# A change to a kernel

A Trainium2 kernel in raw Bass. Each change is traced through the code before it is run; then its result is given, and at the end why.

## The inputs

From the reference program:

~~~python
kernel_name = 'mk_metaformer_d2_conv_nchw128_r2_36a2cf'
~~~

The reference program's inputs, by name, type and shape:

~~~text
x: float32 [4, 64, 128, 128]
L0_conv_s_ll: float32 [64]
L0_conv_s_lh: float32 [64]
L0_conv_s_hl: float32 [64]
L0_conv_s_hh: float32 [64]
L0_conv_w1: float32 [64, 256]
L0_conv_b1: float32 [64]
L0_conv_w2: float32 [256, 64]
L0_conv_b2: float32 [256]
L0_ffn_gate_w: float32 [32, 64]
L0_ffn_gate_b: float32 [32]
L0_ffn_weight1: float32 [32, 65, 256]
L0_ffn_weight2: float32 [32, 257, 64]
L1_conv_w_ud: float32 [64, 64, 9]
L1_conv_w_du: float32 [64, 64, 9]
L1_conv_w_lr: float32 [64, 64, 9]
L1_conv_w_rl: float32 [64, 64, 9]
L1_ffn_router_w: float32 [64, 8]
L1_ffn_router_b: float32 [8]
L1_ffn_expert_w: float32 [8, 64, 64]
L1_ffn_expert_b: float32 [8, 64]
~~~

## The kernel

This version passes the check below. Parts that the changes do not touch are left out, as marked.

~~~python
import numpy as np
import concourse.bass as bass
from concourse import mybir
from contextlib import ExitStack
F32 = mybir.dt.float32
F32R = mybir.dt.float32r
BF16 = mybir.dt.bfloat16
U32 = mybir.dt.uint32
ACT = mybir.ActivationFunctionType
ALU = mybir.AluOpType
AXX = mybir.AxisListType.X
P = 128
B, C, H, W = 4, 64, 128, 128
HP, WP = H // 2, W // 2
JR = 4
N = JR * W
NG = HP // JR
CHUNKS = NG * B
SLOT = B * HP * WP
TOK = HP * W
E0, HID, K0 = 32, 256, 8
# ... lines 22 to 25 left out
PAD = 8
SENTINEL = 2.0
# ... lines 28 to 32 left out
def wait(engine, sem, count):
    if not isinstance(count, int) or count > 0:
        engine.wait_ge(sem, count)
def settle(engine, sem):
    engine.sem_inc(sem, 1)
def pipelined(engine, step, total, unroll, lag, tail=0, head=1):
# ... lines 39 to 49 left out
class Chain:
    def __init__(self, engine, sem, base=0, count=0):
        self.engine, self.sem, self.base, self.count = engine, sem, base, count
    def __call__(self, instruction):
        self.count += 1
        instruction.then_inc(self.sem, 1)
        self.engine.wait_ge(self.sem, self.base + self.count)
def bcast(ap, axis, count):
    out = ap.unsqueeze(axis)
    shape = list(out.shape)
    shape[axis] = count
    return out.to_broadcast(shape)
class Mem:
    def __init__(self, nc, ctx, phase):
        self.nc, self.ctx, self.phase = nc, ctx, phase
    def sb(self, name, shape, dt=F32):
        return self.ctx.enter_context(self.nc.sbuf_tensor(f"{self.phase}_{name}", shape, dt))
    def ps(self, name, shape=(P, 512), dt=F32):
        return self.ctx.enter_context(self.nc.psum_tensor(f"{self.phase}_{name}", list(shape), dt))
# ... lines 69 to 73 left out
def load_mixture(sp, g, a):
    def load(dst, src):
        sp.dma_start(dst, src, allow_slow_non_contiguous=True).then_inc(g.mix_loaded, 16)
# ... lines 77 to 82 left out
class Views:
    def __init__(self, tensor, at):
        self.tensor, self.at = tensor, at
    def take(self, *shape, parts=P):
        n = int(np.prod(shape))
        v = self.tensor[0:parts, self.at:self.at + n]
        self.at += n
        assert self.at <= self.tensor.shape[1]
        if len(shape) == 1:
            return v
        names = "abcde"[:len(shape)]
        sizes = {c: s for c, s in zip(names, shape)}
        return v.rearrange(f"p ({' '.join(names)}) -> p {' '.join(names)}", **sizes)
def setup_block0(nc, g, a):
    with ExitStack() as ctx:
# ... lines 98 to 103 left out
        sg = m.sb("sg", [P, 1])
# ... lines 105 to 109 left out
        psB = m.ps("psB")
        loaded, ident_ready, const_ready = m.sem("loaded"), m.sem("ident"), m.sem("const")
        turned, gate_blocks, gate_centred = m.sem("turned"), m.sem("gblk"), m.sem("gcen")
        rec_ready, rec_turned, exp_ready, chain, done = (
            m.sem("rec"), m.sem("recT"), m.sem("es"), m.sem("chain"), m.sem("done"))
        g.setup_sems = [loaded, ident_ready, const_ready, turned, gate_blocks, gate_centred, rec_ready, rec_turned,
                        exp_ready, chain, done]
        NL = 2 * 8 + 1 + 4 + 1
        with nc.Block() as block:
            @block.sync
            def _(sp):
                def load(dst, src):
                    sp.dma_start(dst, src, allow_slow_non_contiguous=True).then_inc(loaded, 16)
                for h in range(2):
                    part = slice(h * C, h * C + C)
                    load(w1n[:, :, h], a["w1"].rearrange("o (j c) -> o j c", j=4))
                    load(gwn[:, h], a["gate_w"])
                    load(w2n[part, :, 0:C], a["w2"].rearrange("(j c) o -> c j o", j=4))
                    load(w2n[part, :, C:C + 1], a["b2"].rearrange("(j c o) -> c j o", j=4, o=1))
                    for j, s in enumerate(("s_ll", "s_lh", "s_hl", "s_hh")):
                        load(s4[part, j:j + 1], a[s].rearrange("(c o) -> c o", o=1))
                load(g.b1[0:C], a["b1"].rearrange("(c o) -> c o", o=1))
                for q in range(4):
                    load(g.gate_b[q * E0:q * E0 + E0, :], a["gate_b"].rearrange("(e o) -> e o", o=1))
                load(g.w2bias, a["weight2"][:, HID:HID + 1, :].rearrange("e h o -> e (h o)"))
                sp.wait_ge(loaded, 16 * NL)
            @block.gpsimd
            def _(pool):
                pool.memset(g.ident, 0.0).then_inc(ident_ready, 1)
                pool.wait_ge(ident_ready, 1)
                pool.affine_select(out=g.ident, in_=g.ident, compare_op=ALU.not_equal, fill=1.0,
                                   base=0, pattern=[[-1, P]], channel_multiplier=1).then_inc(ident_ready, 1)
            @block.vector
            def _(dve):
                link = Chain(dve, chain)
                link(dve.memset(g.J[:], 0.0))
                dve.memset(g.J[0:C, 0:C], 1.0 / C)
                dve.memset(g.J[C:P, C:P], 1.0 / C)
                dve.memset(g.eps[:, 0:1], EPS_C)
                dve.memset(g.eps[:, 1:2], EPS_T)
                dve.memset(gtb[:], 0.0)
# ... lines 151 to 158 stand in the diff
                link(dve.scalar_tensor_tensor(tmp[:, 1], w2n[:, 3], sg[:], w2n[:, 2], ALU.mult, ALU.add))
                dve.tensor_tensor(tmp[:, 2], tmp[:, 0], tmp[:, 1], ALU.add)
                link(dve.tensor_tensor(tmp[:, 3], tmp[:, 0], tmp[:, 1], ALU.subtract))
                dve.tensor_scalar(g.b2c[:], tmp[:, 2:4, C], 0.5, None, ALU.mult)
                dve.tensor_scalar(bcomb[:], bcast(tmp[:, 2:4, 0:C], 2, 2), 0.5, None, ALU.mult).then_inc(rec_ready, 1)
                dve.wait_ge(turned, 1)
                for h in range(2):
                    last = dve.tensor_copy(gtb[h * C:h * C + C, h * E0:h * E0 + E0],
                                           psG[h * C:h * C + C, 0:E0])
                last.then_inc(gate_blocks, 1)
                dve.wait_ge(exp_ready, 1)
                link(dve.tensor_scalar(es[:], es[:], 0.5, None, ALU.mult))
                dve.tensor_tensor(es[:, 1:2], es[:, 1:2], sg[:], ALU.mult)
                link(dve.tensor_tensor(es[:, 3:4], es[:, 3:4], sg[:], ALU.mult))
                T = psT[:, 0:4 * C].rearrange("p (j o) -> p j o", j=4)
                dve.tensor_scalar(tmp[:, 0, 0:C], T[:, 0], es[:, 0:1], None, ALU.mult)
                link(dve.tensor_scalar(tmp[:, 1, 0:C], T[:, 2], es[:, 2:3], None, ALU.mult))
                dve.scalar_tensor_tensor(tmp[:, 2, 0:C], T[:, 1], es[:, 1:2], tmp[:, 0, 0:C], ALU.mult, ALU.add)
                link(dve.scalar_tensor_tensor(tmp[:, 3, 0:C], T[:, 3], es[:, 3:4], tmp[:, 1, 0:C],
                                              ALU.mult, ALU.add))
                dve.tensor_tensor(g.Alow[:, 0], tmp[:, 2, 0:C], tmp[:, 3, 0:C], ALU.add)
                link(dve.tensor_tensor(g.Alow[:, 1], tmp[:, 2, 0:C], tmp[:, 3, 0:C], ALU.subtract))
# ... lines 181 to 183 left out
                link(dve.tensor_copy(g.Gc, psG[:, 256:256 + 2 * E0]))
            @block.scalar
            def _(act):
                act.wait_ge(loaded, 16 * NL)
                act.activation(es[:], s4[:], ACT.Exp).then_inc(exp_ready, 1)
            @block.tensor
            def _(pe):
                pe.wait_ge(ident_ready, 2)
                pe.wait_ge(loaded, 16 * NL)
                for j in range(4):
                    pe.transpose(psT[:, j * C:j * C + C], w1n[:, j].rearrange("o h c -> o (h c)"), g.ident[0:C, 0:C])
                pe.transpose(psG[:, 0:E0], gwn[:].rearrange("e h c -> e (h c)"), g.ident[0:E0, 0:E0]).then_inc(turned, 1)
                pe.wait_ge(rec_ready, 1)
                for v in range(2):
                    last = pe.transpose(psB[:, v * P:v * P + P], bcomb[:, v].rearrange("p r c -> p (r c)"), g.ident)
# ... lines 199 to 203 left out
def wavelet_mixer(nc, g, a):
# ... lines 205 to 207 left out
    with ExitStack() as ctx:
# ... lines 209 to 216 left out
        s.update(zip(("trstd", "glog"), g.scan_sems[1][4:6]))
# ... lines 218 to 228 left out
        with nc.Block() as block:
            @block.sync
            def _(sp):
# ... lines 232 to 254 left out
                for sem in g.setup_sems:
# ... lines 256 to 270 left out
            def _(pe):
# ... lines 272 to 290 left out
                def gate_logits(pair):
                    wait(pe, s["x1"], 2 * pair + 2)
                    wait(pe, s["glog"], pair)
# ... lines 294 to 296 left out
                def token_variance(pair, c):
                    wait(pe, s["tsquared"], 2 * pair + 2)
# ... lines 299 to 335 left out
            def _(act):
# ... lines 337 to 341 left out
                def log_of_variance(c):
                    wait(act, s["var"], c + 1)
                    wait(act, s["normed"], c - 1)
                    act.activation(rr[c % 2], va[:], ACT.Ln, bias=g.eps[:, 0:1]).then_inc(s["lnv"], 1)
                def rstd(c):
                    act.wait_ge(s["lnv"], c + 1)
                    act.activation(rr[c % 2], rr[c % 2], ACT.Exp, scale=-0.5).then_inc(s["rstd"], 1)
                def copy_low(c):
                    wait(act, s["low"], c + 1)
                    wait(act, s["rec"], c - 1)
                    act.activation(lowS[c % 2], tv[:, 0:N // 2], ACT.Identity, bias=g.b1[:]).then_inc(s["low_s"], 1)
                def token_rstd(pair):
                    wait(act, s["tvar"], 2 * pair + 2)
                    wait(act, s["glog"], pair)
                    act.activation(trs, tv[:], ACT.Ln, bias=g.eps[:, 1:2]).then_inc(s["tln"], 1)
                    act.wait_ge(s["tln"], pair + 1)
                    act.activation(trs, trs, ACT.Exp, scale=-0.5).then_inc(s["trstd"], 1)
# ... lines 359 to 376 left out
            def _(pool):
                def low_of_square(c):
                    wait(pool, s["high"], c + 1)
                    pool.tensor_tensor(sq_lo[:], sq[c % 2], sq_hi[:].bitcast(F32), ALU.subtract).then_inc(s["parts"], 1)
                def low_of_x(c):
                    wait(pool, s["xhigh"], c + 1)
                    wait(pool, s["centred"], c - 1)
                    pool.tensor_tensor(xl[c % 2][:], buf(c), xh[c % 2][:].bitcast(F32), ALU.subtract
# ... lines 385 to 393 left out
            def _(dve):
# ... lines 395 to 399 left out
                def add_restored(c):
                    wait(dve, s["rec"], c + 1)
                    xv = buf(c).rearrange("p (q v) -> p v q", v=2)
                    for v in range(2):
                        last = dve.scalar_tensor_tensor(xv[:, v], rec[:, v * (N // 2):(v + 1) * (N // 2)],
                                                        g.b2c[:, v:v + 1], xv[:, v], ALU.add, ALU.add)
# ... lines 406 to 410 left out
                def normalise(c):
                    wait(dve, s["rstd"], c + 1)
                    wait(dve, s["low"], c - 1)
                    dve.tensor_tensor(nn[c % 2], xc[c % 2][:], rr[c % 2], ALU.mult).then_inc(s["normed"], 1)
                def copy_tokens(c):
                    wait(dve, s["tturned"], c + 1)
                    wait(dve, tok_out[c % 4], c // 4 * 16)
                    dve.tensor_copy(ts[c % 4], tt[:]).then_inc(s["tcopied"], 1)
                def scale_logits(pair):
                    k, p = divmod(pair, B // 2)
                    wait(dve, s["trstd"], pair + 1)
# ... lines 422 to 427 stand in the diff
                    if now(c - 3):
                        add_restored(c - 3)
                    if now(c):
                        high_of_square(c)
                    if now(c + 2):
# ... lines 433 to 471 stand in the diff
                for sem in g.scan_sems[1][4:6]:
                    sp.sem_clear(sem)
# ... lines 474 to 496 stand in the diff
                dve.wait_ge(swapped, 1)
                link(dve.tensor_tensor(mg, psw[:, 0:2], mg, ALU.max))
                link(dve.tensor_scalar(nb, mg, g.gate_b[:], -1.0, ALU.add, ALU.mult))
# ... lines 500 to 519 stand in the diff
                dve.tensor_tensor(cmp1, them[0], mine[0], ALU.is_equal)
                link(dve.tensor_tensor(cmp2, them[1], mine[1], ALU.is_lt))
                link(dve.tensor_tensor(cmp1, cmp1, cmp2, ALU.mult))
                link(dve.tensor_tensor(cmp2, them[0], mine[0], ALU.is_gt))
                link(dve.tensor_tensor(cmp1, cmp1, cmp2, ALU.add))
                link(dve.tensor_reduce(cnt, cmp1, AXX, ALU.add))
                dve.tensor_tensor(zt, own[:, :, 16], oth[:, :, 16], ALU.add)
                link(dve.tensor_tensor(chosen, cnt, bcast(thr, 1, 2), ALU.is_lt))
                dve.reciprocal(rz, zt)
                dve.tensor_tensor(lst, chosen, own[:, :, 0:K0], ALU.mult)
# ... lines 530 to 536 stand in the diff
                link(dve.tensor_tensor(xcg, gath, bcast(mean, 3, C), ALU.subtract))
                link(dve.tensor_tensor(sqg, xcg, xcg, ALU.mult))
                link(dve.tensor_reduce(var, sqg, AXX, ALU.add))
                dve.tensor_scalar(var, var, 1.0 / C, None, ALU.mult).then_inc(vln, 1)
                dve.wait_ge(vexp, 2)
                link(dve.tensor_tensor(wgt, wgt, var, ALU.mult))
# ... lines 543 to 567 stand in the diff
                act.wait_ge(biased, 1)
# ... lines 569 to 600 stand in the diff
                    last = pe.matmul(psp[0:C, p * 2 * E0:(p + 1) * 2 * E0], pooled[:, p], sel64,
                                     start=True, stop=True)
# ... lines 603 to 615 stand in the diff
                          start=True, stop=False, skip_group_check=True)
                for e in range(E0):
                    for t in range(2):
                        last = pe.matmul(out[:, e * B:e * B + B], g.W2[:, e, t, :], hT[:, t, e * B:e * B + B],
                                         start=False, stop=(e == E0 - 1 and t == 1), skip_group_check=True)
                last.then_inc(out_r, 1)
                pe.wait_ge(oT_r, 1)
                for p in range(2):
                    last = pe.transpose(pst[:, p * C:p * C + C], oT[0:C, p].rearrange("p b h e -> p (b h e)"),
                                        g.ident[0:C, 0:C])
                last.then_inc(outT_r, 1)
def apply_and_first_scan(nc, g, a):
# ... lines 628 to 632 left out
    with ExitStack() as ctx:
        m = Mem(nc, ctx, "af")
        sq_hi, sq_lo, Jr = [m.sb(f"sqh{i}", [P, N], F32R) for i in range(2)], m.sb("sql", [P, N], F32R), g.Jr
        dl = [m.ps(f"dl{i}") for i in range(2)]
        vv = dl[1]
        xc = [m.ps(f"xc{u}", (P, 2 * N))[:].rearrange("p (h n) -> p h n", h=2)[:, :, 0:N // 2] for u in range(2)]
        ps = [m.ps(f"ps{r}") for r in range(2)]
# ... lines 640 to 642 left out
        s.update(zip(("high", "parts"), g.setup_sems[0:2]))
        Xv = g.X[:].rearrange("p (s n) -> p s n", s=2)
        Xl = g.X[:].rearrange("p (s b j w) -> p s b j w", s=2, b=B, j=HP)
        early = [Xv[:, 1, (b + 1) * HP * WP - N:(b + 1) * HP * WP] for b in range(B)]
        late = [g.E[:, b * N:b * N + N] for b in range(B)]
        inner = slice(2, 2 + 64)
        sq_early = [Xv[:, 0, (b + 1) * HP * WP - N:(b + 1) * HP * WP] for b in range(2)]
        sq_late = [g.E[:, (B + b) * N:(B + b) * N + N] for b in range(2)]
# ... lines 651 to 659 left out
        with nc.Block() as block:
            @block.sync
            def _(sp):
# ... lines 663 to 675 left out
                for b in range(B):
                    sp.wait_ge(x2_out[b], 16 * NG)
            @block.tensor
            def _(pe):
# ... lines 680 to 691 left out
                def delta(n):
                    k, p = divmod(n // 2, 2)
                    at = p * (TOK + PAD) + k * N
# ... lines 695 to 700 left out
                def centre(n):
                    wait(pe, s["x2"], n + 1)
                    wait(pe, s["normed"], n - 1)
                    src = buf(n).rearrange("p (q v) -> p v q", v=2)
                    for h, v in ((0, 0), (1, 1), (0, 1), (1, 0)):
                        rows = slice(h * C, h * C + C)
# ... lines 707 to 731 left out
            def _(act):
# ... lines 733 to 739 left out
                def rstd(n):
                    wait(act, s["var"], n + 1)
                    act.activation(sq(n), vv[:], ACT.Ln, bias=g.eps[:, 0:1]).then_inc(s["lnv"], 1)
                    act.wait_ge(s["lnv"], n + 1)
                    act.activation(sq(n), sq(n), ACT.Exp, scale=-0.5).then_inc(s["rstd"], 1)
# ... lines 745 to 761 left out
            def _(dve):
# ... lines 763 to 767 left out
                def scan_line(n):
# ... lines 769 to 780 left out
                    dve.scalar_tensor_tensor(x, conv, 0.0, x, ALU.max, ALU.add).then_inc(s["full"], 1)
                    split(x, n)
                def add_delta(n):
                    dve.wait_ge(s["delta"], n + 1)
                    dve.wait_ge(xin[n % B], n // B * 16 + 16)
                    dve.tensor_tensor(buf(n), dl[n % 2][:], buf(n), ALU.add).then_inc(s["x2"], 1)
                def norm(n):
                    k, b = divmod(n, B)
                    at = b * HP * WP + k * (JR * WP)
# ... lines 790 to 803 left out
def scan_weights(nc, g, a, passes, in_x):
    with ExitStack() as ctx:
# ... lines 806 to 809 left out
        ident = v.take(P) if in_x else m.sb("id", [P, P])
        loads = 16 * 2 * len(passes)
        psa, psb = ([m.ps(f"{n}{i}") for i in range(2)] for n in ("a", "b"))
        loaded, idr, turned, copied, chain, done, pads = g.weight_sems
        A8 = 8
        def blocks(t, pi):
            Tv = t.rearrange("p (d po c) -> p d po c", d=ND, po=2)
            rows = slice(pi * C, pi * C + C)
# ... lines 818 to 820 left out
        with nc.Block() as block:
# ... lines 822 to 829 left out
            def _(pe):
                pe.wait_ge(loaded, loads)
                pe.wait_ge(idr, 1)
                for n, i in enumerate(passes):
# ... lines 834 to 838 left out
                    last.then_inc(turned, 1)
            @block.scalar
            def _(act):
                for n in range(len(passes)):
                    act.wait_ge(turned, n + 1)
                    wait(act, done, n - 1)
                    act.activation(wf[n % 2][:, 0:A8], psa[n % 2][:].rearrange("p (t c) -> p t c", t=A8), ACT.Copy)
                    act.activation(wf[n % 2][:, A8], psb[n % 2][:, 0:C], ACT.Copy).then_inc(copied, 1)
            @block.vector
            def _(dve):
                link = Chain(dve, chain)
                dve.tensor_tensor(ident[:], g.Cm[:], g.J[:], ALU.add).then_inc(idr, 1)
# ... lines 851 to 854 left out
                for n, i in enumerate(passes):
# ... lines 856 to 869 left out
                    last.then_inc(done, 1)
                dve.wait_ge(pads, 2 if in_x else 3)
                dve.wait_ge(done, len(passes))
def scan_pass(nc, g, a, i):
    vertical, reverse, turn = i < 2, i % 2 == 1, i == 1
    with ExitStack() as ctx:
        m = Mem(nc, ctx, f"s{i}")
        ps = [m.ps(f"ps{r}") for r in range(2)]
        hi_ready, full_ready, lo_ready, conv_done, turned, staged = g.scan_sems[i % 2]
# ... lines 879 to 890 left out
        with nc.Block() as block:
# ... lines 892 to 918 left out
            def _(dve):
# ... lines 920 to 924 left out
                def step(n):
# ... lines 926 to 934 left out
                    if turn:
                        full = g.ybuf[slot][:]
                        wait(dve, turned, n // 2)
# ... lines 938 to 948 left out
            if turn:
                @block.scalar
                def _(act):
                    def pair_of_rows(k):
# ... lines 953 to 958 left out
                        last.then_inc(turned, 1)
# ... lines 960 to 962 left out
            else:
                @block.scalar
                def _(act):
                    stored = turned
                    def fetch(n):
                        wait(act, stored, n - RING)
                        act.activation(xs[n % RING][:], line(*place(n)), ACT.Copy).then_inc(staged, 1)
                    def store(n):
                        act.wait_ge(full_ready, n)
                        act.wait_ge(lo_ready, n + 1)
                        act.activation(line(*place(n)), xs[n % RING][:], ACT.Copy).then_inc(stored, 1)
# ... lines 974 to 979 left out
def top2_mixture(nc, g, a, y_out):
    G2 = 2 * E1
    BLOCKS = 6
    ROWS = BLOCKS * G2
    TILES = N // P
# ... lines 985 to 992 left out
    with ExitStack() as ctx:
# ... lines 994 to 997 left out
        bhi, bias = m.sb("bhi", [ROWS, 2 * C], F32R), m.sb("bias", [ROWS, 2 * C], F32R)
# ... lines 999 to 1028 left out
        def xview(t, i):
            k, u = divmod(t, 2)
            at = (2 * u + i) * HP * WP + k * (JR * WP)
# ... lines 1032 to 1040 left out
        with nc.Block() as block:
# ... lines 1042 to 1081 left out
            def _(pe):
# ... lines 1083 to 1089 left out
                def tiles(t, i):
                    n = 2 * t + i
                    wait(pe, s["xcs"], n + 1)
                    for bank, t0, done, free in order:
# ... lines 1094 to 1096 left out
                        for v in range(2):
                            at = (t0 + v) * P
                            last = pe.matmul(bank[:, v * TW:v * TW + TW], nS[t % 2][i][:, at:at + P], rx[:],
                                             start=True, stop=True)
                        last.then_inc(s[done], 1)
                def turn_gates(t, i, read):
# ... lines 1103 to 1109 left out
                    last.then_inc(s["turned"], 1)
                def broadcast(t, q):
# ... lines 1112 to 1115 left out
                    for h in range(2):
                        at = h * E1 + 2 * ep
                        last = pe.matmul(pg[q % 2][:, h * N:h * N + N], sel[:, at:at + 2].rearrange("p e c -> p (e c)"),
                                         gT[i][:], start=True, stop=True)
                    last.then_inc(s["bcast"], 1)
# ... lines 1121 to 1130 left out
                for t in range(STEPS):
                    near, ex = t - 2, t - 3
# ... lines 1133 to 1152 left out
            def _(act):
# ... lines 1154 to 1160 left out
                def copy_centred(t, i):
# ... lines 1162 to 1165 left out
                    act.activation(nS[t % 2][i][:], bankA[:], ACT.Copy).then_inc(s["xcs"], 1)
                def read_tiles(t, i):
# ... lines 1168 to 1171 left out
                    for bank, t0, done, free in order:
                        wait(act, s[done], n + 1)
                        rows = (i * TILES + t0) * 2
# ... lines 1175 to 1180 left out
                        act.activation(L0[:, rows:rows + 4, :].rearrange("p (t h) e -> p t (h e)", h=2),
                                       tv[:, :, P:TW], ACT.Copy).then_inc(s["logits"], 1)
# ... lines 1183 to 1185 left out
                def rstd(t):
                    act.activation(LV[:], V[:], ACT.Ln, bias=g.eps[:, 1:2], scale=1.0 / C).then_inc(s["lnv"], 1)
                    wait(act, s["gates"], t - 1)
                    act.wait_ge(s["lnv"], t + 1)
                    act.activation(R[t % 2][:], LV[:], ACT.Exp, scale=-0.5).then_inc(s["rstd"], 1)
                def copy_gates(t, i):
                    n = 2 * t + i
                    wait(act, s["turned"], n + 1)
                    wait(act, s["zmm"], (n - 1) * EP)
                    act.activation(gT[i][:], bankB[0:ROWS, :], ACT.Copy).then_inc(s["gcopied"], 1)
                high_part(0, 0)
                for t in range(STEPS):
                    near, ex = t - 2, t - 3
# ... lines 1199 to 1205 left out
                    if now(t - 1):
                        wait(act, s["shifted"], t)
                        act.activation(EX[:], L[:], ACT.Exp).then_inc(s["exp"], 1)
# ... lines 1209 to 1218 left out
            def _(pool):
                def x3(t, i):
                    wait(pool, x2_in[t % 2][i], (t // 2) * 16 + 16)
                    xv = xview(t, i).rearrange("p v (j w) -> p v j w", j=JR)
                    pool.tensor_tensor(xv, natural(x2[t % 2][i][:]), xv, ALU.add).then_inc(s["x3"], 1)
# ... lines 1224 to 1228 left out
                def scale(t):
                    wait(pool, s["rstd"], t + 1)
                    wait(pool, s["logits"], 4 * t + 4)
                    pool.tensor_tensor(L[:], L0[:], over(R[t % 2][:]), ALU.mult).then_inc(s["logits_used"], 1)
# ... lines 1233 to 1235 left out
                def weigh(t):
# ... lines 1237 to 1240 left out
                    pool.tensor_tensor(F1[:], F1[:], EX[:], ALU.mult).then_inc(s["weighed"], 1)
                def split(t):
# ... lines 1243 to 1245 left out
                    wait(pool, s["turned"], 2 * t - 2)
# ... lines 1247 to 1254 left out
                    pool.tensor_tensor(gp[u][:, :, 2], gp[u][:, :, 1].bitcast(F32), none, ALU.add).then_inc(s["gates"], 1)
# ... lines 1256 to 1273 left out
            def _(dve):
# ... lines 1275 to 1297 left out
                def z_of(t, q):
                    i, ep = divmod(q, EP)
                    wait(dve, s["bcast"], t * UNITS + q + 1)
# ... lines 1301 to 1303 left out
                    dve.tensor_tensor(Z[q % 4][:], pg[q % 2][:].rearrange("p (h n) -> p h n", h=2), nd[t % 2][i][:],
                                      ALU.mult).then_inc(s["z"], 1)
# ... lines 1306 to 1312 left out
                def choose(t, n):
# ... lines 1314 to 1321 left out
                    elif n == 1:
                        before(1)
                        dve.tensor_tensor(L[:], L[:], over(m1[:]), ALU.subtract).then_inc(s["shifted"], 1)
# ... lines 1325 to 1377 left out
def metaformer_kernel(nc, a, out):
    g = Shared()
    with ExitStack() as ctx:
        m = Mem(nc, ctx, "g")
        g.x1s = nc.dram_tensor("x1s", [CHUNKS, P, N], F32).ap()
        g.x1tok = nc.dram_tensor("x1tok", [B, HP, W, P], F32).ap()
        g.x2s = nc.dram_tensor("x2s", [CHUNKS, P, N], F32).ap()
        g.Cm, g.Jr = m.sb("Cm", [P, P]), m.sb("J", [P, P], F32R)
        g.J = g.Jr[:].bitcast(F32)
        g.eps = m.sb("eps", [P, 2])
# ... lines 1388 to 1391 left out
        g.scan_sems = [[m.sem(f"{n}{r}") for n in ("hi", "full", "lo", "conv", "turned", "staged")] for r in range(2)]
        g.X = m.sb("X", [P, 2 * SLOT])
        v = Views(g.X, 0)
        g.xr = [v.take(N) for _ in range(XBUFS)]
        g.sq, g.rr, g.nn, g.tsq = ([v.take(N) for _ in range(2)] for _ in range(4))
        g.lowS = [v.take(N // 2) for _ in range(2)]
        g.ts = [v.take(N) for _ in range(4)]
        g.trs = v.take(N)
        v = Views(g.X, 2 * (TOK + PAD))
        g.W1, g.W2 = v.take(E0, HID), v.take(E0, 2, C)
        g.ident, g.Alow, g.Brec, g.Gc = v.take(P), v.take(2, C), v.take(2, P), v.take(2 * E0)
        g.w2bias = v.take(C, parts=E0)
        g.small_at = v.at
# ... lines 1405 to 1410 stand in the diff
            expert_choice(nc, g, a)
            g.Thi, g.Tlo = ({0: me.sb(n, [P, ND * P], F32R)} for n in ("Th", "Tl"))
            g.yh, g.yl = me.sb("yh0", [P, B, 68], F32R), me.sb("yl0", [P, B, 68], F32R)
            scan_weights(nc, g, a, (0,), True)
            apply_and_first_scan(nc, g, a)
        g.wexp, g.bn = m.sb("wexp", [P, E1 // 2, C]), m.sb("bn", [12 * E1, C])
        g.rbias, g.rt = m.sb("rbias", [P, E1]), m.sb("rt", [P, 2 * E1])
        with ExitStack() as mid:
# ... lines 1419 to 1425 left out
        top2_mixture(nc, g, a, out)
_INPUTS = {"x": "x", "s_ll": "L0_conv_s_ll", "s_lh": "L0_conv_s_lh", "s_hl": "L0_conv_s_hl",
           "s_hh": "L0_conv_s_hh", "w1": "L0_conv_w1", "b1": "L0_conv_b1", "w2": "L0_conv_w2",
           "b2": "L0_conv_b2", "gate_w": "L0_ffn_gate_w", "gate_b": "L0_ffn_gate_b",
           "weight1": "L0_ffn_weight1", "weight2": "L0_ffn_weight2", "w_ud": "L1_conv_w_ud",
           "w_du": "L1_conv_w_du", "w_lr": "L1_conv_w_lr", "w_rl": "L1_conv_w_rl",
           "router_w": "L1_ffn_router_w", "router_b": "L1_ffn_router_b",
           "expert_w": "L1_ffn_expert_w", "expert_b": "L1_ffn_expert_b"}
# ... lines 1434 to 1440 stand in the diff
        arrays[f"in_{name}"] = arr
        args[short] = nc.dram_tensor(f"in_{name}", arr.shape, mybir.dt.from_np(arr.dtype),
                                     kind="ExternalInput").ap()
    y = nc.dram_tensor("y", (B, C, H, W), F32, kind="ExternalOutput").ap()
    metaformer_kernel(nc, args, y)
    return run_bass_kernel_spmd(nc, [arrays], core_ids=[0]).results[0]["y"]
~~~

## The check

Each version is built for the chip and then run in the instruction-level simulator with its race detector on. The run must end, and the outputs must be finite and agree with the reference within bounds. A version can fail by a data race, a semaphore race, a deadlock, NaN or inf, wrong values, a read of memory that it has not written, or a refusal by the build. The simulator fills memory that was never written with NaN and refuses most reads of bytes that still belong to an earlier tile. The race detector takes semaphore waits and drains, with what follows from them, as order. Queue order serves between TensorE's matmuls and transposes, except in the row-tile case below; on another engine it does not order a compute instruction's write after an earlier compute instruction's read, whatever the distance. It also counts as data races, when nothing orders them, two engines on one PSUM bank and 32-partition quadrant, reads included; two matmuls from different row tiles of one tiling mode into one bank and quadrant; and two Pool instructions in which different Q7 cores both read or both write the same 16 partitions, the cores being counted from each operand's start partition. A wait on an engine's compute instruction covers its earlier compute instructions. Most reads of SBUF or PSUM bytes last written under another tensor's name are refused, padding included.

## Change 1, to the kernel above

~~~diff
--- before.py
+++ after.py
@@ -151,8 +151,23 @@
                 dve.memset(g.b1[C:P], 0.0)
                 dve.memset(g.E[:, TOK:TOK + PAD], SENTINEL)
                 dve.memset(sg[0:C], 1.0)
-                link(dve.memset(sg[C:P], -1.0))
+                dve.memset(sg[C:P], -1.0)
+                for q in range(4):
+                    part = slice(q * E0, q * E0 + E0)
+                    dve.memset(g.hpc[part], float(P * (q % 2)))
+                    for p in range(2):
+                        dve.memset(g.base[part, p:p + 1], float((2 * p + q // 2) * 2 * TOK + q % 2))
+                for i in range(K0):
+                    last = dve.memset(g.thr[:, i:i + 1], float(K0 - i))
+                link(last)
                 dve.wait_ge(ident_ready, 2)
+                for q in range(4):
+                    dve.tensor_copy(g.swapm[:, q * E0:q * E0 + E0], g.ident[:, (q ^ 1) * E0:(q ^ 1) * E0 + E0])
+                for b2 in range(2):
+                    dve.tensor_tensor(g.sel64[:, b2 * E0:b2 * E0 + E0],
+                                      g.ident[:, 2 * b2 * E0:2 * b2 * E0 + E0],
+                                      g.ident[:, (2 * b2 + 1) * E0:(2 * b2 + 2) * E0], ALU.add)
+                dve.tensor_copy(g.sele[0:E0], bcast(g.ident[0:E0, 0:E0], 2, B))
                 dve.tensor_tensor(g.Cm[:], g.ident, g.J[:], ALU.subtract).then_inc(const_ready, 1)
                 dve.wait_ge(loaded, 16 * NL)
                 dve.scalar_tensor_tensor(tmp[:, 0], w2n[:, 1], sg[:], w2n[:, 0], ALU.mult, ALU.add)
@@ -422,6 +437,11 @@
                     wait(dve, s["logits"], 2 * pair + 2)
                     at = p * (TOK + PAD) + k * N
                     dve.tensor_tensor(g.E[:, at:at + N], lg[:], trs, ALU.mult).then_inc(s["glog"], 1)
+                def block_top(pair):
+                    k, p = divmod(pair, B // 2)
+                    at = p * (TOK + PAD) + k * N
+                    wait(dve, s["glog"], pair + 1)
+                    dve.max(out=g.cand[:, p, k * K0:k * K0 + K0], in_=g.E[:, at:at + N])
                 for c in range(2):
                     high_of_x(c)
                 for c in range(CHUNKS + LAG + 1):
@@ -433,39 +453,54 @@
                         high_of_x(c + 2)
                     if now(c - 5) and c % 2 == 0:
                         scale_logits((c - 5) // 2)
+                    if c >= 7 and c % 2 == 1:
+                        block_top((c - 7) // 2)
                     if now(c - 1):
                         normalise(c - 1)
                     if now(c - 3):
                         copy_tokens(c - 3)
+def choice_constants(g):
+    v = Views(g.X, g.small_at)
+    g.swapm, g.sel64, g.sele, g.hpc, g.thr, g.base = (
+        v.take(P), v.take(2 * E0), v.take(E0, B), v.take(1), v.take(K0), v.take(2))
+    g.small_at = v.at
 def expert_choice(nc, g, a):
+    GROUPS = 4
+    ROUNDS = E0 // GROUPS
+    SHARE = 6 * N
     with ExitStack() as ctx:
         m = Mem(nc, ctx, "ec")
-        v = Views(g.X, 0)
-        e2 = [v.take(TOK + PAD), v.take(TOK + PAD)]
+        swapm, sel64, sele, hpc, thr, base = g.swapm, g.sel64, g.sele, g.hpc, g.thr, g.base
+        ex = Views(g.X, 0).take(2 * TOK + PAD)
         v = Views(g.X, g.small_at)
         gath, xcg = v.take(2, K0, C), v.take(2, K0, C)
         sqg = gath
-        mx, swapm, sel64, sele = v.take(2, 8), v.take(P), v.take(2 * E0), v.take(E0, B)
-        own, oth, hpc, thr = v.take(2, 17), v.take(2, 17), v.take(1), v.take(K0)
-        mg, nb, zt, rz, base = v.take(2), v.take(2), v.take(2), v.take(2), v.take(2)
+        mx, own, oth = v.take(2, 8), v.take(2, 17), v.take(2, 17)
+        mg, nb, zt, rz = v.take(2), v.take(2), v.take(2), v.take(2)
         oT = v.take(2, 2, 2, E0)
         v.at -= 4 * K0 * K0
         cmp1, cmp2 = v.take(2, K0, K0), v.take(2, K0, K0)
         cnt, chosen, lst, lst2, wgt = (v.take(2, K0) for _ in range(5))
         jf = v.take(2, K0)
         mean, var, pooled = v.take(2, K0), v.take(2, K0), v.take(2, C)
-        pT, hT = v.take(P), v.take(2, E0 * B)
+        hT = v.take(2, E0 * B)
+        hid = g.W1[:, 0:ROUNDS, :]
         idx = m.sb("idx", [P, 2, K0], U32)
         jdx = m.sb("jdx", [P, 2, K0], U32)
         rows = m.sb("rows", [P, 2, K0], U32)
-        psw, pso, psp, psh, pst = (m.ps(n) for n in ("psw", "pso", "psp", "psh", "pst"))
+        pT = m.sb("pT", [P, E0, 32])
+        warm = m.sb("warm", [P, 1])
+        psw, psp, pst = (m.ps(n) for n in ("psw", "psp", "pst"))
+        psh = m.ps("psh", (P, ROUNDS * HID))
         chain, swap_ready, swapped, biased, exped, packed, swapped2, rows_ready, gathered = (
             m.sem(n) for n in ("chain", "swr", "sw", "nb", "exp", "pk", "sw2", "rows", "gath"))
         indexed, vln, vexp, pooled_r, poolT, pT_r, hid_r, hT_r, out_r, oT_r, outT_r, done = (
             m.sem(n) for n in ("mi", "vln", "vexp", "pool", "poolT", "pT", "hid", "hT", "out", "oT", "outT", "dn"))
+        hid_s, hid_t, removed, padded_r, shared, mixed = g.setup_sems[2:8]
         pair_of = [g.E[:, 0:TOK], g.E[:, TOK + PAD:2 * TOK + PAD]]
-        padded = [g.E[:, 0:TOK + PAD], g.E[:, TOK:2 * TOK + PAD]]
-        data_of = [e2[0][:, 0:TOK], e2[1][:, PAD:TOK + PAD]]
+        rest_of = [g.E[:, 0:TOK + PAD], g.E[:, TOK:2 * TOK + PAD]]
+        data_of = [ex[:, 0:TOK], ex[:, TOK + PAD:2 * TOK + PAD]]
+        padded = [ex[:, 0:TOK + PAD], ex[:, TOK:2 * TOK + PAD]]
         with nc.Block() as block:
             @block.sync
             def _(sp):
@@ -474,23 +509,9 @@
             @block.vector
             def _(dve):
                 link = Chain(dve, chain)
-                link(dve.memset(g.D[:], 0.0))
-                for q in range(4):
-                    part = slice(q * E0, q * E0 + E0)
-                    dve.memset(hpc[part], float(P * (q % 2)))
-                    for p in range(2):
-                        dve.memset(base[part, p:p + 1], float((2 * p + q // 2) * 2 * TOK + q % 2))
-                    dve.tensor_copy(swapm[:, q * E0:q * E0 + E0], g.ident[:, (q ^ 1) * E0:(q ^ 1) * E0 + E0])
-                for i in range(K0):
-                    dve.memset(thr[:, i:i + 1], float(K0 - i))
-                for b2 in range(2):
-                    dve.tensor_tensor(sel64[:, b2 * E0:b2 * E0 + E0],
-                                      g.ident[:, 2 * b2 * E0:2 * b2 * E0 + E0],
-                                      g.ident[:, (2 * b2 + 1) * E0:(2 * b2 + 2) * E0], ALU.add)
-                dve.tensor_copy(sele[0:E0], bcast(g.ident[0:E0, 0:E0], 2, B))
-                dve.memset(pT[C:C + 1], 1.0)
+                dve.memset(pT[C:C + 1], 1.0).then_inc(padded_r, 1)
                 for p in range(2):
-                    last = dve.max(out=mx[:, p], in_=pair_of[p])
+                    last = dve.max(out=mx[:, p], in_=g.cand[:, p])
                 link(last)
                 dve.tensor_copy(mg, mx[:, :, 0]).then_inc(swap_ready, 1)
                 dve.wait_ge(swap_ready, 1)
@@ -500,20 +521,18 @@
                 dve.tensor_scalar(nb, nb, g.gate_b[:], None, ALU.add).then_inc(biased, 1)
                 for p in range(2):
                     dve.max_index(out=idx[:, p], in_max=mx[:, p], in_values=pair_of[p]).then_inc(indexed, 1)
-                dve.wait_ge(indexed, 2)
-                dve.tensor_single_scalar(jdx[:], idx[:], 7, ALU.logical_shift_right)
-                link(dve.tensor_copy(own[:, :, K0:2 * K0], idx[:]))
+                    dve.wait_ge(indexed, p + 1)
+                    dve.tensor_single_scalar(jdx[:, p], idx[:, p], 7, ALU.logical_shift_right)
+                    link(dve.tensor_copy(own[:, p, K0:2 * K0], idx[:, p]))
+                    dve.tensor_scalar(rows[:, p], own[:, p, K0:2 * K0], 2.0, base[:, p:p + 1],
+                                      ALU.mult, ALU.add).then_inc(rows_ready, 1)
                 link(dve.tensor_copy(jf, jdx[:]))
-                for p in range(2):
-                    last = dve.tensor_scalar(rows[:, p], own[:, p, K0:2 * K0], 2.0, base[:, p:p + 1],
-                                             ALU.mult, ALU.add)
-                last.then_inc(rows_ready, 1)
+                link(dve.scalar_tensor_tensor(jf, jf, float(P), own[:, :, K0:2 * K0], ALU.mult, ALU.add))
                 dve.wait_ge(exped, 4)
-                link(dve.scalar_tensor_tensor(jf, jf, float(P), own[:, :, K0:2 * K0], ALU.mult, ALU.add))
                 dve.tensor_scalar(own[:, :, K0:2 * K0], jf, hpc, None, ALU.add).then_inc(packed, 1)
                 dve.wait_ge(packed, 1)
                 dve.wait_ge(swapped2, 1)
-                link(dve.tensor_copy(oth, pso[:, 0:34].rearrange("p (a b) -> p a b", a=2)))
+                link(dve.tensor_copy(oth, psw[:, 64:98].rearrange("p (a b) -> p a b", a=2)))
                 shape = [P, 2, K0, K0]
                 mine = [own[:, :, i * K0:i * K0 + K0].unsqueeze(3).to_broadcast(shape) for i in range(2)]
                 them = [oth[:, :, i * K0:i * K0 + K0].unsqueeze(2).to_broadcast(shape) for i in range(2)]
@@ -530,7 +549,9 @@
                 link(dve.tensor_scalar(lst2, chosen, -SENTINEL, SENTINEL, ALU.mult, ALU.add))
                 dve.tensor_tensor(wgt, lst, bcast(rz, 2, K0), ALU.mult)
                 link(dve.tensor_tensor(lst2, lst2, lst, ALU.add))
-                link(dve.match_replace(out=e2[0], in_to_replace=lst2[:, 0], in_values=padded[0], imm_value=0.0))
+                dve.wait_ge(padded_r, 3)
+                dve.match_replace(out=rest_of[0], in_to_replace=lst2[:, 0], in_values=padded[0], imm_value=0.0
+                                  ).then_inc(removed, 1)
                 dve.wait_ge(gathered, 16 * 2 * K0)
                 link(dve.tensor_reduce(mean, gath, AXX, ALU.add))
                 link(dve.tensor_scalar(mean, mean, 1.0 / C, None, ALU.mult))
@@ -543,25 +564,14 @@
                 link(dve.tensor_tensor(xcg, xcg, bcast(wgt, 3, C), ALU.mult))
                 dve.tensor_reduce(pooled, xcg.rearrange("p a k c -> p a c k"), AXX, ALU.add
                                   ).then_inc(pooled_r, 1)
-                dve.wait_ge(poolT, 1)
-                dve.tensor_copy(pT[0:C], psp[0:C, 0:P]).then_inc(pT_r, 1)
-                link(dve.match_replace(out=e2[1], in_to_replace=lst2[:, 1], in_values=padded[1], imm_value=0.0))
-                for p in range(2):
-                    dve.tensor_tensor(pair_of[p], pair_of[p], data_of[p], ALU.subtract).then_inc(done, 1)
-                dve.wait_ge(out_r, 1)
-                src = psp[0:C, 256:256 + E0 * B].rearrange("p (e a b) -> p a b e", e=E0, a=2)
-                for h in range(2):
-                    last = dve.tensor_copy(oT[0:C, :, :, h], src)
-                last.then_inc(oT_r, 1)
-                dve.wait_ge(outT_r, 1)
-                for b in range(B):
-                    p, b2 = divmod(b, 2)
-                    for h in range(2):
-                        q = slice((2 * b2 + h) * E0, (2 * b2 + h + 1) * E0)
-                        last = dve.tensor_scalar(g.D[q, p, h * C:h * C + C], pst[q, p * C:p * C + C],
-                                                 rz[q, p:p + 1], None, ALU.mult)
-                last.then_inc(done, 1)
-                dve.wait_ge(done, 3)
+                dve.wait_ge(removed, 1)
+                dve.match_replace(out=rest_of[1], in_to_replace=lst2[:, 1], in_values=padded[1], imm_value=0.0
+                                  ).then_inc(removed, 1)
+                dve.wait_ge(removed, 2)
+                dve.tensor_tensor(pair_of[0][:, SHARE:TOK], data_of[0][:, SHARE:TOK], pair_of[0][:, SHARE:TOK],
+                                  ALU.subtract).then_inc(done, 1)
+                dve.tensor_tensor(pair_of[1], data_of[1], pair_of[1], ALU.subtract).then_inc(done, 1)
+                dve.wait_ge(done, 2)
             @block.scalar
             def _(act):
                 load_ln_exp(nc, act)
@@ -569,32 +579,65 @@
                 for p in range(2):
                     act.activation(own[:, p, 0:K0], mx[:, p], ACT.Exp, bias=nb[:, p:p + 1]).then_inc(exped, 1)
                 for p in range(2):
-                    act.wait_ge(indexed, p + 1)
-                    act.activation(pair_of[p], pair_of[p], ACT.Exp, bias=nb[:, p:p + 1],
+                    act.activation(data_of[p], pair_of[p], ACT.Exp, bias=nb[:, p:p + 1],
                                    accum_out=own[:, p, 16:17]).then_inc(exped, 1)
                 act.wait_ge(vln, 1)
                 act.activation(var, var, ACT.Ln, bias=g.eps[:, 1:2]).then_inc(vexp, 1)
                 act.wait_ge(vexp, 1)
                 act.activation(var, var, ACT.Exp, scale=-0.5).then_inc(vexp, 1)
-                act.wait_ge(hid_r, 1)
-                act.activation(hT, psh[:, 0:2 * E0 * B].rearrange("p (t n) -> p t n", t=2), ACT.Gelu
-                               ).then_inc(hT_r, 1)
+                act.activation(warm[:], g.eps[:, 0:1], ACT.Gelu)
+                act.wait_ge(padded_r, 3)
+                act.wait_ge(poolT, 1)
+                act.activation(pT[0:C, :, 0:B], psp[0:C, 0:P].rearrange("p (b e) -> p e b", b=B), ACT.Copy
+                               ).then_inc(pT_r, 1)
+                for r in range(0, ROUNDS, 2):
+                    act.wait_ge(hid_r, r + 2)
+                    act.activation(hid[:, r:r + 2], psh[:, r * HID:(r + 2) * HID].rearrange("p (r n) -> p r n", r=2),
+                                   ACT.Copy).then_inc(hid_s, 1)
+                turned = psh[:].rearrange("p (r t j x) -> p t r j x", r=ROUNDS, t=2, j=GROUPS)
+                act.wait_ge(hid_t, 1)
+                for t in range(2):
+                    last = act.activation(hT[:, t].rearrange("p (r j b) -> p r j b", r=ROUNDS, j=GROUPS),
+                                          turned[:, t, :, :, 0:B], ACT.Gelu)
+                last.then_inc(hT_r, 1)
+                act.wait_ge(out_r, 1)
+                src = psp[0:C, 256:256 + E0 * B].rearrange("p (e a b) -> p a b e", e=E0, a=2)
+                for h in range(2):
+                    last = act.activation(oT[0:C, :, :, h], src, ACT.Copy)
+                last.then_inc(oT_r, 1)
+                act.wait_ge(outT_r, 1)
+                for b in range(B):
+                    p, b2 = divmod(b, 2)
+                    for h in range(2):
+                        q = slice((2 * b2 + h) * E0, (2 * b2 + h + 1) * E0)
+                        last = act.activation(g.D[q, p, h * C:h * C + C], pst[q, p * C:p * C + C], ACT.Copy,
+                                              scale=rz[q, p:p + 1])
+                last.then_inc(mixed, 1)
+                act.wait_ge(mixed, 1)
             @block.gpsimd
             def _(pool):
-                pool.wait_ge(rows_ready, 1)
+                pool.memset(ex[:, TOK:TOK + PAD], SENTINEL).then_inc(padded_r, 1)
+                pool.memset(pT[0:C], 0.0)
+                pool.memset(g.D[:], 0.0).then_inc(padded_r, 1)
                 for p in range(2):
+                    pool.wait_ge(rows_ready, p + 1)
                     for i in range(K0):
                         pool.indirect_dma_start(
                             out=gath[:, p, i, :], out_offset=None,
                             in_=g.x1tok.rearrange("b j w (h c) -> (b j w h) c", h=2),
                             in_offset=bass.IndirectOffsetOnAxis(ap=rows[:, p, i:i + 1], axis=0),
                         ).then_inc(gathered, 16)
+                pool.wait_ge(pooled_r, 1)
+                pool.wait_ge(removed, 1)
+                pool.tensor_tensor(pair_of[0][:, 0:SHARE], data_of[0][:, 0:SHARE], pair_of[0][:, 0:SHARE],
+                                   ALU.subtract).then_inc(shared, 1)
+                pool.wait_ge(shared, 1)
             @block.tensor
             def _(pe):
                 pe.wait_ge(swap_ready, 1)
                 pe.matmul(psw[:, 0:2], swapm, mg, start=True, stop=True).then_inc(swapped, 1)
                 pe.wait_ge(packed, 1)
-                pe.matmul(pso[:, 0:34], swapm, own.rearrange("p a b -> p (a b)"), start=True, stop=True
+                pe.matmul(psw[:, 64:98], swapm, own.rearrange("p a b -> p (a b)"), start=True, stop=True
                           ).then_inc(swapped2, 1)
                 pe.wait_ge(pooled_r, 1)
                 for p in range(2):
@@ -603,13 +646,18 @@
                 last.then_inc(poolT, 1)
                 pe.wait_ge(pT_r, 1)
                 pe.wait_ge(g.experts_loaded, 16 * 3 * 8)
-                pooled_of = pT[0:C + 1].rearrange("p (b e) -> p e b", b=B)
-                for e in range(E0):
+                for r in range(ROUNDS):
+                    for j in range(GROUPS):
+                        e = GROUPS * r + j
+                        last = pe.matmul(psh[32 * j:32 * j + 32, r * HID:(r + 1) * HID], pT[0:C + 1, e],
+                                         g.W1[0:C + 1, e, :], start=True, stop=True)
+                    last.then_inc(hid_r, 1)
+                for r in range(ROUNDS):
+                    pe.wait_ge(hid_s, r // 2 + 1)
                     for t in range(2):
-                        at = (t * E0 + e) * B
-                        last = pe.matmul(psh[:, at:at + B], g.W1[0:C + 1, e, t * P:t * P + P],
-                                         pooled_of[:, e], start=True, stop=True)
-                last.then_inc(hid_r, 1)
+                        at = r * HID + t * P
+                        last = pe.transpose(psh[:, at:at + P], hid[:, r, t * P:t * P + P], g.ident)
+                last.then_inc(hid_t, 1)
                 pe.wait_ge(hT_r, 1)
                 out = psp[0:C, 256:256 + E0 * B]
                 pe.matmul(out, g.w2bias, sele[0:E0].rearrange("p e b -> p (e b)"),
@@ -1405,6 +1453,8 @@
         with ExitStack() as early:
             me = Mem(nc, early, "g")
             g.E = me.sb("E", [P, 2 * TOK + PAD])
+            g.cand = me.sb("cand", [P, B // 2, NG * K0])
+            choice_constants(g)
             setup_block0(nc, g, a)
             wavelet_mixer(nc, g, a)
             g.D = me.sb("D", [P, B // 2, P])
@@ -1434,7 +1484,7 @@
 def kernel(**inputs):
     import concourse.bacc as bacc
     from concourse.bass_utils import run_bass_kernel_spmd
-    nc = bacc.Bacc("TRN2", target_bir_lowering=False, num_devices=1)
+    nc = bacc.Bacc("TRN2", target_bir_lowering=False, num_devices=1, dynamic_dma_scratch_size=8192)
     arrays, args = {}, {}
     for short, name in _INPUTS.items():
         arr = np.ascontiguousarray(inputs[name])
~~~

### Trace

1. The hunks in order.
- Setup DVE: `sg[C:P]` loses its own link. `g.hpc`, `g.base`, `g.thr` are memset and one `link(last)` follows. After `ident_ready` 2, `g.swapm`, `g.sel64` and `g.sele` are built.
- Wavelet DVE: `block_top` writes `g.cand` from `g.E`, called at odd c >= 7.
- `choice_constants` takes views of `g.X` at `small_at`.
- Expert choice: `ex` replaces `e2`; `pT` and `warm` become SBUF tensors; `psh` becomes 2048 columns; `pso` goes; six semaphores come from `g.setup_sems[2:8]`.
- DVE, ACT, Pool and PE streams are reordered, with a share of the subtraction on Pool and grouped expert matmuls.
- The driver allocates `g.cand` and calls `choice_constants`; the DMA scratch becomes 8192 bytes.

2. Do the new `g.X` views overlap? 2·(TOK+PAD)=16400; W1 adds 8192, W2 4096, ident..Gc 576, w2bias 64, so `small_at`=29328. Constants take 128+64+128+1+8+2=331, giving 29659. gath and xcg reach 31707; mx, own, oth 31791; four pairs 31799; oT 32055, then back 256 to 31799; cmp1 and cmp2 32055; five lists 32135; jf 32151; mean, var, pooled 32311; hT 32567. That is under 32768. `ex` covers 0 to 16392, below W1 at 16400.

3. Setup ordering. `link(last)` waits on the final `thr` memset, which covers `sg` before the first use as a scalar operand. The ident reads follow `dve.wait_ge(ident_ready, 2)`, and the later links cover the copies.

4. Loop bounds. `scale_logits` runs at even c: c=6 pair 0, c=8 pair 1, c=68 pair 31. `block_top` runs at c=7 pair 0, c=39 pair 16, c=69 pair 31. `range(CHUNKS + LAG + 1)` ends at 64+LAG. LAG of 5 or 6 gives exactly 32 calls. At 4 the last candidate block would be missing, at 7 pair 32 would wait for `glog` 33. The line defining LAG is left out, so this stays a residual risk; the deepest stage printed is `c - 5`, which agrees with 5.

5. Is `cand` valid? Pair 31: k=15, p=1, columns 120 to 128 of 128. Each call waits `glog` pair+1. Top 8 of sixteen blocks' top 8 is the top 8 of 8192, duplicates included. The last `dve.max` carries no increment, and the next block reads `cand` with no link before it. Does the block end order it? The passing code clears `glog` from sync at the start of that same block, while the printed loop's last DVE increment of it has no printed later wait. This suggests completion at the block boundary, though the closing lines themselves are not printed.

6. Borrowed semaphores: const, turned, gblk, gcen, rec, recT. Wavelet's sync walks `g.setup_sems`, its body left out; `apply` already reuses 0 and 1 from zero. `padded_r` gets three increments (DVE row C, Pool pad, Pool D), and the Pool `pT[0:C]` memset lies before the last. Consumers wait for 3, so no mix can satisfy them.

7. ACT now writes `data_of[p]` in `ex` without waiting for `indexed`. It only reads `pair_of`, as `max_index` does, so both are reads. `nb` is behind `biased`. `exped` reaches 4, and DVE waits for 4 before packing.

8. Index path. p=0: `indexed` 1, shift, linked copy into own[8:16], rows, `rows_ready` 1; p=1 likewise to 2. Pool waits p+1 before its 8 gathers. The overwrite of own[8:16] by the `jf` sum comes after two links that cover the earlier row reads. The PE reads own after `packed`, and its output at psw 64:98 comes after DVE's linked read of psw 0:2.

9. match_replace. Input 0 is ex[0:8200] with the pad last, input 1 is ex[8192:16392] with the pad first. Unchosen entries of `lst2` are 2.0 and hit the eight sentinels; exponentials are at most about 1. Output 0 goes to E[0:8200] after `exped` 4 (ACT reads) and `indexed` 2 (DVE reads). Output 1 overlaps E[8192:8200], and `dve.wait_ge(removed, 1)` orders that. Then data − rest gives the chosen value at chosen places and 0 elsewhere, as before.

10. The split. Pool takes columns 0:3072 after `removed` 1, DVE 3072:8192 after `removed` 2; disjoint from each other and from the second replace. All operands are SBUF fp32. Pool closes with `shared`, DVE with `done` 2; `mixed` carries what was the third.

11. PSUM. Three single banks plus 2048·4 bytes=4 banks gives 7 of 8. Matmul r, j writes psh[32j:32j+32, 256r:256r+256]: r=0,1 in bank 0, r=7 in bank 3, never crossing. K=65 and M=32 give one row tile and four column tiles. The second `start=True` in a bank clears bits, not data (the Trainium skill, PSUM page), and nothing accumulates there.

12. hid over W1. ACT at r=0 waits `hid_r` 2, so experts 0 to 7 have been read before W1[:,0:2] is written; at r=6 it waits 8 and writes slots 6 and 7. It reads bank r/2 while PE writes a later one. Transposes r wait r//2+1: r=0,1 need 1, r=7 needs 4, and four increments exist. Each transposes into a bank already copied. Could a transpose disturb an ACT read? Bank 1's transposes wait for 2, so no.

13. Layout. hid partition 32j+x becomes column 32j+x of block (r,t), and `turned` takes x in 0:4, so hT index is (4r+j)·4+b = e·B+b, matching W2's use. All 128 partitions are written; spare columns hold the bias only. pT: columns 4:32 zero from Pool, row C ones from DVE, pooled from ACT after `padded_r` 3. Bytes are written under their own name first.

14. Tail. oT aliases cmp1 and cmp2, last read by DVE before `pooled_r`; ACT writes oT after `out_r`, downstream. D's diagonal writes follow Pool's zeroing through `padded_r`. `scale=rz[q, p:p+1]` is a [32,1] pointer, which the Trainium skill's ScalarE page describes as an allowed operand; bias is left immediate for Copy. psp's bank is read by ACT only between `out_r` and `oT_r`, when PE waits.

15. Space: cand 1024 and pT 4096 bytes plus small, against 8192 freed from scratch. Growth is covered. Sixteen gathers of 128 rows each use the smaller ring; the Trainium skill gives no count limit that this meets.

16. Weighing: no certain fault was met. The riskiest new access is ACT's write of `hid` over W1, closed by `act.wait_ge(hid_r, r + 2)`. The unseen LAG and the block boundary before the `cand` read are what remains. The forecast is that this version should pass.

Verdict before the run: it passes the check (chance of passing: 80 in 100).

### Result

The version passed the check. It also gave the right result on a Trainium2 chip.

## Why change 1 passed

A near version failed with a data race:

~~~text
PsumBankConflict: PSUM bank conflict (core 0): Activation READ(ec_psh) and the earlier PE WRITE(ec_psh) both use PSUM bank 3, partitions 0-31, and nothing orders them: the earlier instruction is PE instruction #977 and engine Activation is only synchronized with PE instructions through #976.
Prior Instruction I-5348 :  PE Matmult out=[dt.float32@ec_psh_set+256:[[2048, 32], [1, 256]]] in=[dt.float32@g_X_set+17424:[[32768, 65], [1, 256]], dt.float32@ec_pT_set+128:[[1024, 65], [1, 32]]] start_tensor_calc=True stop_tensor_calc=True tile_size=(128, 32) tile_position=(0, 0) 
[cut]
~~~

From that version to this one:

~~~diff
--- before.py
+++ after.py
@@ -591,7 +591,8 @@
                 act.activation(pT[0:C, :, 0:B], psp[0:C, 0:P].rearrange("p (b e) -> p e b", b=B), ACT.Copy
                                ).then_inc(pT_r, 1)
-                for r in range(ROUNDS):
-                    act.wait_ge(hid_r, r + 1)
-                    act.activation(hid[:, r], psh[:, r * HID:(r + 1) * HID], ACT.Copy).then_inc(hid_s, 1)
+                for r in range(0, ROUNDS, 2):
+                    act.wait_ge(hid_r, r + 2)
+                    act.activation(hid[:, r:r + 2], psh[:, r * HID:(r + 2) * HID].rearrange("p (r n) -> p r n", r=2),
+                                   ACT.Copy).then_inc(hid_s, 1)
                 turned = psh[:].rearrange("p (r t j x) -> p t r j x", r=ROUNDS, t=2, j=GROUPS)
                 act.wait_ge(hid_t, 1)
@@ -653,5 +654,5 @@
                     last.then_inc(hid_r, 1)
                 for r in range(ROUNDS):
-                    pe.wait_ge(hid_s, min(r // 2 * 2 + 2, ROUNDS))
+                    pe.wait_ge(hid_s, r // 2 + 1)
                     for t in range(2):
                         at = r * HID + t * P
~~~

The easiest place to break is `psh`. One round fills `HID` = 256 fp32 columns, so rounds 2k and 2k+1 share a 2 KiB bank. The near version read round r after `act.wait_ge(hid_r, r + 1)`. Its message names PE #977, writing `ec_psh_set+256`. The weight offset 17424 − 16400 = 1024 and the `pT` offset 128 both give expert 4, so this is round 1, j = 0. The wait reached only #976, the last matmul of round 0. The ACT read is therefore likely round 0's, at different columns of the same bank and quadrant.

The deciding rule is in the message and the PSUM skill page: two engines on one bank and 32-partition quadrant must be ordered, even at disjoint columns.

Here `act.wait_ge(hid_r, r + 2)` at r = 0, 2, 4, 6 waits for 2, 4, 6, 8. Both rounds of a bank are complete before ACT reads it, and PE's matmul rounds go on only in later banks.

On the way back, `pe.wait_ge(hid_s, r // 2 + 1)` waits for 1, 1, 2, 2, 3, 3, 4, 4, matching the four increments. A transpose enters a bank only after ACT has copied it. The old waits, up to 8, with only four increments would stall (not run).

The trace in hindsight. The forecast was right. Step 12 decided it, with the bank split of step 11: ACT reads a bank only after both its rounds, and transposes follow the copy.

Step 14 is false: "psp's bank is read by ACT only between `out_r` and `oT_r`". ACT also reads `psp[0:C, 0:P]` after `poolT`; `pe.wait_ge(pT_r, 1)` protects that read.

Step 4 is false: "the deepest stage printed is `c - 5`". `block_top((c - 7) // 2)` is deeper. `LAG` was guessed from left-out lines; the pass leaves 5 or 6 as likely.

Step 5 rested on unprinted block-end behaviour and step 6 on an unprinted clearing body; the pass shows neither was reported as a fault. Step 15's smaller scratch sufficed in the simulator and on the chip.

To carry over. When a consumer reads part of a PSUM tensor while TensorE still fills it, compute how many producer rounds share each 2 KiB bank and 32-partition quadrant and check that the wait covers all of them, or that TensorE waits for the read before it writes the rest. If the read is batched, recount the return semaphore too.
